# A change to a kernel

A Trainium2 kernel in Tile. Each change is traced through the code before it is run; then its result is given, and at the end why.

## The inputs

The reference program's inputs, by name, type and shape:

~~~text
x: float32 [4, 32, 128, 128]
L0_conv_norm1_w: float32 [1]
L0_conv_norm1_b: float32 [1]
L0_conv_Kcw: float32 [1, 32, 32, 17, 2]
L0_conv_Ksw: float32 [32, 1]
L0_conv_Qcw: float32 [1, 32, 32, 17, 2]
L0_conv_Qsw: float32 [32, 1]
L0_conv_Vcw: float32 [1, 32, 32, 17, 2]
L0_conv_Vsw: float32 [32, 1]
L0_conv_Pcw: float32 [32, 1, 64, 33, 2]
L0_conv_Psw: float32 [1, 32]
L0_conv_attn_w: float32 [1]
L0_conv_attn_b: float32 [1]
L0_conv_norm2_w: float32 [1]
L0_conv_norm2_b: float32 [1]
L0_conv_m0cw: float32 [1, 1, 64, 33, 2]
L0_conv_m0sw: float32 [1, 1]
L0_conv_m1cw: float32 [1, 1, 64, 33, 2]
L0_conv_m1sw: float32 [1, 1]
L0_conv_mon_w: float32 [1]
L0_conv_mon_b: float32 [1]
L1_attn_W1: float32 [256, 16]
L1_attn_b1: float32 [16]
L1_attn_w2: float32 [16, 1]
L1_attn_b2: float32 [1]
L1_ffn_router_w: float32 [128, 8]
L1_ffn_router_b: float32 [8]
L1_ffn_expert_w: float32 [8, 128, 128]
L1_ffn_expert_b: float32 [8, 128]
~~~

## The kernel

This version passes the check below. Parts that the changes do not touch are left out, as marked.

~~~python
import numpy as np
import concourse.bass as bass
import concourse.tile as tile
from concourse import mybir
from concourse.masks import make_identity
F32 = mybir.dt.float32
AF = mybir.ActivationFunctionType
ALU = mybir.AluOpType
AX = mybir.AxisListType
PSUM = bass.MemoryType.PSUM
P = 128
B, T, H, C = 4, 32, 128, 128
NH = 32
KX, KY = 64, 33
KA = 17
GI = 8
NPIX = H * C
A = 16
GROUP_SIZES = (6, 5, 5)
DSCALE = 128.0
NE = 8
IC = 1024
NB = IC // P
QC = 512
QB = QC // P
(N1W, N1B, AW, AB, N2W, N2B, MW, MB, S0, S1, B2) = range(11)
B1, W2, RB = 11, 27, 43
NSMALL = 51
def _constants():
    w = np.arange(P)
    kx = np.concatenate([np.arange(32), np.arange(-32, 0)])
    ky = np.arange(KY)
    th = 2 * np.pi / P
    c, s = np.cos(th * np.outer(w, kx)), np.sin(th * np.outer(w, kx))
    rows = np.concatenate([c, -s, s, c, -c, s], 1)
    inv_rows = np.concatenate(
        [np.concatenate([c.T, -s.T], 0), np.concatenate([s.T, c.T], 0)], 1
    )
    angle = th * np.outer(w, ky)
    cols = np.concatenate([np.cos(angle), -np.sin(angle)], 1) / NPIX
    twice = np.where(ky == 0, 1.0, 2.0)[:, None]
    inv_cols = np.concatenate([twice * np.cos(angle.T), -twice * np.sin(angle.T)], 0)
    p = np.arange(P)
    same = (p[:, None] % 32 == np.arange(32)[None, :]).astype(np.float64)
    block = (p[:, None] // 32 == np.arange(4)[None, :]).astype(np.float64)
    by_p = np.concatenate([rows, inv_rows, cols, same, block], 1)
    return by_p.astype(np.float32), inv_cols.astype(np.float32)
NCONST = 384 + 256 + 2 * KY + 32 + 4
def _signs():
    groups = []
    a = 0
    for m in GROUP_SIZES:
        s = np.zeros((A + 1, 2**m), np.float32)
        for n in range(2**m):
            for i in range(m):
                s[a + i, n] = -1.0 if n >> i & 1 else 1.0
# ... lines 57 to 63 stand in the diff
    nc.vector.tensor_scalar(ve, var, eps, None, ALU.add)
    nc.gpsimd.tensor_tensor(out, ve, nhalf.to_broadcast([P, n]), ALU.pow)
def layer0(tc, x, kcw, qcw, vcw, pcw, m0cw, m1cw, heads, small_row, by_p, inv_cols, x1):
    nc = tc.nc
    pools = [tc.tile_pool(name="l0_const", bufs=1), tc.tile_pool(name="l0_ps", bufs=2, space=PSUM)]
    const, ps = (p.__enter__() for p in pools)
    cst = const.tile([P, NCONST], F32, name="cst")
    nc.sync.dma_start(out=cst, in_=by_p)
    icol = const.tile([2 * KY, P], F32, name="icol")
    nc.sync.dma_start(out=icol, in_=inv_cols)
    row_1, row_i, row_m = (cst[:, i : i + 128] for i in (0, 128, 256))
    inv_re, inv_im = cst[:, 384:512], cst[:, 512:640]
    cols = cst[:, 640 : 640 + 2 * KY]
    same = cst[:, 640 + 2 * KY : 672 + 2 * KY]
    block = cst[:, 672 + 2 * KY : 676 + 2 * KY]
    par = const.tile([P, NSMALL], F32, name="par")
    nc.sync.dma_start(out=par, in_=small_row.partition_broadcast(P))
    ident = const.tile([P, P], F32, name="ident")
    make_identity(nc, ident)
    mean_w = const.tile([P, P], F32, name="mean_w")
    nc.vector.memset(mean_w, 1.0 / NPIX)
    nhalf = const.tile([P, 1], F32, name="nhalf")
    nc.vector.memset(nhalf, -0.5)
    mcw = []
    for name, src in (("m0cw", m0cw), ("m1cw", m1cw)):
        t = const.tile([P, KY, 2], F32, name=f"{name}_t")
        for half in range(2):
            nc.scalar.dma_start(out=t[half * KX : (half + 1) * KX], in_=src)
        mcw.append(t)
    w_re = const.tile([P, KA, NH], F32, name="w_re")
    w_im = const.tile([P, KA, NH], F32, name="w_im")
    qk = const.tile([NH, NH], F32, name="qk")
    g_re = const.tile([P, 9, P], F32, name="g_re")
    g_im = const.tile([P, 9, P], F32, name="g_im")
    hs = const.tile([NH, 4], F32, name="hs")
    nc.scalar.dma_start(out=hs, in_=heads)
    ks, qs, vs, psw = (hs[:, i : i + 1] for i in range(4))
    pv = const.tile([NH, 1], F32, name="pv")
    nc.vector.tensor_mul(pv, psw, vs)
    with tc.tile_pool(name="l0_prep", bufs=1) as prep:
        def padded(src, name):
            raw = prep.tile([NH, 32, KA, 2], F32, name=f"{name}_raw")
            nc.sync.dma_start(out=raw, in_=src)
            out = []
            for ri in range(2):
                t = prep.tile([NH, KX, KA], F32, name=f"{name}_{ri}")
# ... lines 110 to 114 left out
                op = ALU.add if ri == 0 else ALU.subtract
                nc.vector.tensor_tensor(t[:, 1:, 0], c0[:, 1:], c0[:, :0:-1], op)
                nc.vector.tensor_scalar(t[:, 1:, 0], t[:, 1:, 0], 0.5, None, ALU.mult)
                if ri == 1:
                    nc.vector.memset(t[:, 0:1, 0], 0.0)
                out.append(t)
# ... lines 121 to 124 left out
        nc.vector.tensor_scalar(k_re, k_re, ks, None, ALU.add)
        nc.vector.tensor_scalar(q_re, q_re, qs, None, ALU.add)
# ... lines 127 to 129 left out
        for part, (a, b, c, d, op) in enumerate(
            (
                (q_re, k_re, q_im, k_im, ALU.add),
                (q_im, k_re, q_re, k_im, ALU.subtract),
            )
        ):
# ... lines 136 to 138 left out
            for half in range(2):
                view = wd[:, :, half, :].rearrange("n y x -> n x y")
                nc.vector.tensor_scalar(view, t1, 128.0, None, ALU.mult)
            nc.vector.tensor_scalar(wd[:, 0], wd[:, 0], 0.5, None, ALU.mult)
            dst = (w_re, w_im)[part]
            for y0 in range(0, KA, 16):
                n = min(16, KA - y0)
                pt = ps.tile([P, 16, NH], F32, name="pt", tag="a")
                for y in range(n):
                    nc.tensor.transpose(
                        pt[:, y, :],
                        wd[:, y0 + y].rearrange("n h x -> n (h x)"),
                        ident[:NH, :NH],
                    )
                nc.vector.tensor_copy(dst[:, y0 : y0 + n], pt[:, :n])
        nc.vector.memset(w_re[96:97, 0], 0.0)
        qk1 = prep.tile([NH, 1], F32, name="qk1")
        nc.vector.tensor_scalar(qk1, qs, ks, 128.0, ALU.mult, ALU.mult)
        qkd = prep.tile([NH, NH], F32, name="qkd")
        nc.vector.tensor_scalar(qkd, ident[:NH, :NH], qk1, None, ALU.mult)
        ones_n = prep.tile([NH, NH], F32, name="ones_n")
        nc.vector.memset(ones_n, 1.0)
        pq = ps.tile([NH, NH], F32, name="pq", tag="a")
        nc.tensor.matmul(pq, ones_n, qkd, start=True, stop=True)
        nc.vector.tensor_copy(qk, pq)
        pw = prep.tile([NH, KX, KY, 2], F32, name="pw")
        nc.sync.dma_start(out=pw, in_=pcw)
        p1 = prep.tile([NH, KX, KA], F32, name="p1")
        nc.vector.tensor_scalar(p1, pw[:, :, :KA, 0], psw, None, ALU.add)
        gd = prep.tile([NH, KY, P], F32, name="gd")
        for ri, (b, d, op) in enumerate(
            ((v_re, v_im, ALU.subtract), (v_im, v_re, ALU.add))
        ):
            g = gd[:, :, :KX].rearrange("n y x -> n x y")
            nc.vector.tensor_scalar(g, pw[:, :, :, ri], vs, None, ALU.mult)
            nc.vector.tensor_mul(t1, p1, b)
            nc.vector.tensor_mul(t2, pw[:, :, :KA, 1], d)
            nc.vector.tensor_tensor(t1, t1, t2, op)
            nc.vector.tensor_tensor(g[:, :, :KA], g[:, :, :KA], t1, ALU.add)
            nc.vector.tensor_copy(gd[:, :, KX:], gd[:, :, :KX])
            dst = (g_re, g_im)[ri]
            for q in range(4):
                n = len(range(q, KY, 4))
                nc.sync.dma_start(
                    out=dst[32 * q : 32 * q + 32, :n, :], in_=gd[:, q::4, :]
                )
    work = [
        tc.tile_pool(name="l0_big", bufs=2),
        tc.tile_pool(name="l0_grp", bufs=2),
        tc.tile_pool(name="l0_small", bufs=4),
    ]
    big, grp, small = (p.__enter__() for p in work)
    pools += work
# ... lines 192 to 198 left out
    def image_means(src):
        n = src.shape[1]
        s = small.tile([P, n], F32, name="s", tag=f"s{n}")
        nc.vector.tensor_reduce(s, src, AX.X, ALU.add)
        m = ps.tile([P, n], F32, name="m", tag="stat")
        nc.tensor.matmul(m, mean_w, s, start=True, stop=True)
        return m
    def inorm(src, out, w=None, b=None):
        n = src.shape[1]
        full = [P, n, C]
        m = image_means(src)
        nc.vector.tensor_tensor(out, src, m.unsqueeze(2).to_broadcast(full), ALU.subtract)
        sq = grp.tile(full, F32, name="sq", tag="sq", bufs=2)
        nc.scalar.activation(sq, out, AF.Square)
        v = image_means(sq)
        r = small.tile([P, n], F32, name="r", tag="r")
        _inv_std(nc, small, r, v, 1e-5, nhalf)
        if w is not None:
            nc.vector.tensor_scalar(r, r, w, None, ALU.mult)
        nc.vector.tensor_mul(out, out, r.unsqueeze(2).to_broadcast(full))
        if b is not None:
            nc.scalar.activation(out, out, AF.Identity, bias=b)
    def transform(images, mirrored=None):
        z = grp.tile([P, 2, GI, KY], F32, name="z", tag="z", bufs=4)
        for k in range(0, GI, 4):
            pi = ps.tile([P, 4, P], F32, name="pi", tag="a")
            for j in range(4):
                nc.tensor.transpose(pi[:, j], images[k + j], ident)
            it = grp.tile([P, 4, P], F32, name="it", tag="z", bufs=4)
            evacuate(it, pi)
            pz = ps.tile([P, 4, 2, KY], F32, name="pz", tag="b")
            for j in range(4):
                nc.tensor.matmul(pz[:, j], it[:, j], cols, start=True, stop=True)
            evacuate(z[:, :, k : k + 4], pz.rearrange("w t r y -> w r t y"))
        px = ps.tile([P, GI, KY], F32, name="px", tag="a")
        nc.tensor.matmul(px, row_1, z[:, 0], start=True, stop=False)
        nc.tensor.matmul(px, row_i, z[:, 1], start=False, stop=True)
        pxi = ps.tile([P, GI, KY], F32, name="pxi", tag="b")
        nc.tensor.matmul(pxi, row_i, z[:, 0], start=True, stop=False)
        nc.tensor.matmul(pxi, row_m, z[:, 1], start=False, stop=True)
        if mirrored is not None:
            pm = ps.tile([P, GI], F32, name="pm", tag="stat")
            nc.tensor.matmul(pm, row_1, z[:, 0, :, KY - 1], start=True, stop=True)
            nc.vector.tensor_copy(mirrored, pm)
        return px, pxi
    def inverse(spec, take):
        v = grp.tile([P, GI, 2, KY], F32, name="v", tag="z", bufs=4)
        for ri, rows in enumerate((inv_re, inv_im)):
            pv2 = ps.tile([P, GI, KY], F32, name="pv2", tag="ab"[ri])
            nc.tensor.matmul(pv2, rows, spec, start=True, stop=True)
            evacuate(v[:, :, ri], pv2)
        for k in range(0, GI, 4):
            pt = ps.tile([2 * KY, 4, P], F32, name="pt", tag="a")
            for j in range(4):
                nc.tensor.transpose(pt[:, j], v[:, k + j].rearrange("w r y -> w (r y)"), ident)
            vt = grp.tile([2 * KY, 4, P], F32, name="vt", tag="z", bufs=4)
            evacuate(vt, pt)
            four = ps.tile([P, 4, C], F32, name="four", tag="b")
# ... lines 257 to 259 left out
    for b in range(B):
        xt = big.tile([P, T, C], F32, name=f"x_{b}", tag="x")
# ... lines 262 to 265 left out
        def group_mean(parts):
            tot = small.tile([P, 32], F32, name="tot", tag="tot")
            nc.vector.tensor_reduce(tot, parts.rearrange("p k g -> p g k"), AX.X, ALU.add)
            m = ps.tile([P, 32], F32, name="gm", tag="stat")
            nc.tensor.matmul(m, mean_w, tot, start=True, stop=True)
# ... lines 271 to 273 left out
        def over(t):
            return t.unsqueeze(2).unsqueeze(1).to_broadcast([P, GI, 32, 4])
        parts = small.tile([P, T // GI, 32], F32, name="parts", tag="parts")
        for k in range(T // GI):
            sl = xt[:, k * GI : (k + 1) * GI]
            nc.vector.tensor_reduce(
                parts[:, k], sl.rearrange("p h (g f) -> p g h f", f=4), AX.XY, ALU.add
            )
        gm = group_mean(parts)
        parts = small.tile([P, T // GI, 32], F32, name="parts", tag="parts")
        for k in range(T // GI):
            sl = slice(k * GI, (k + 1) * GI)
            nc.vector.tensor_tensor(grouped(y[:, sl]), grouped(xt[:, sl]), over(gm), ALU.subtract)
            sq = grp.tile([P, GI, C], F32, name="sq", tag="sq", bufs=2)
            nc.scalar.activation(sq, y[:, sl], AF.Square)
            nc.vector.tensor_reduce(
                parts[:, k], sq.rearrange("p h (g f) -> p g h f", f=4), AX.XY, ALU.add
            )
        gv = group_mean(parts)
        gr = small.tile([P, 32], F32, name="gr", tag="gr")
        _inv_std(nc, small, gr, gv, 1e-5, nhalf)
        xn = big.tile([P, C, T], F32, name=f"xn_{b}", tag="xn", bufs=1)
# ... lines 296 to 298 left out
        for g in range(0, T, GI):
            yg = y[:, g : g + GI]
            nc.vector.tensor_tensor(grouped(yg), grouped(yg), over(gr), ALU.mult)
            inorm(
                yg,
                xn[:, :, g : g + GI].rearrange("w c t -> w t c"),
                par[:, N1W : N1W + 1],
                par[:, N1B : N1B + 1],
            )
            i = slice(g, g + GI)
            px, pxi = transform([xn[:, :, g + t] for t in range(GI)], xs[:, i])
            nc.scalar.copy(xf[:, :, i], px.rearrange("p t y -> p y t"))
# ... lines 311 to 314 left out
        so = ps.tile([T, T], F32, name="so", tag="stat")
        xh = small.tile([P, T], F32, name="xh", tag="xh")
        nc.vector.tensor_scalar(xh, xs, 0.5, None, ALU.mult)
# ... lines 318 to 321 left out
        nc.vector.tensor_tensor(
            sod,
            ident[:T, :T].unsqueeze(2).to_broadcast([T, T, T]),
            so.unsqueeze(1).to_broadcast([T, T, T]),
            ALU.mult,
        )
        sc = ps.tile([NH, T, T], F32, name="sc", tag="sc", bufs=1)
        for yy in range(KA):
            xs_b = xf[:, yy].unsqueeze(1).to_broadcast(tt)
            pa = grp.tile(tt, F32, name="pa", tag="pr", bufs=3)
            nc.vector.tensor_tensor(pa, xf[:, yy].unsqueeze(2).to_broadcast(tt), xs_b, ALU.mult)
            pb = grp.tile(tt, F32, name="pb", tag="pr", bufs=3)
            nc.gpsimd.tensor_tensor(pb, xi[:, yy].unsqueeze(2).to_broadcast(tt), xs_b, ALU.mult)
            for wt, pp in ((w_re, pa), (w_im, pb)):
                for h in range(2):
                    th = slice(16 * h, 16 * h + 16)
                    nc.tensor.matmul(
                        sc[:, th],
                        wt[:, yy],
                        pp[:, th],
                        start=yy == 0 and wt is w_re,
                        stop=False,
                    )
        for h in range(2):
            th = slice(16 * h, 16 * h + 16)
# ... lines 347 to 350 left out
        mx = small.tile([NH, T], F32, name="mx", tag="mx")
        nc.vector.tensor_reduce(mx, sc, AX.X, ALU.max)
        nc.vector.tensor_tensor(ph, sc, mx.unsqueeze(2).to_broadcast(nn), ALU.subtract)
        nc.scalar.activation(ph, ph, AF.Exp)
        sm = small.tile([NH, T], F32, name="sm", tag="mx")
        nc.vector.tensor_reduce(sm, ph, AX.X, ALU.add)
        nc.vector.reciprocal(sm, sm)
        nc.vector.tensor_tensor(ph, ph, sm.unsqueeze(2).to_broadcast(nn), ALU.mult)
# ... lines 359 to 361 left out
        cp = small.tile([P, T], F32, name="cp", tag="cp")
        for h in range(2):
            th = slice(16 * h, 16 * h + 16)
            cm = ps.tile([P, 16, T], F32, name="cm", tag="a")
            nc.tensor.matmul(cm, pv.to_broadcast([NH, P]), pr[0:NH, th], start=True, stop=True)
            cd = grp.tile([P, 16, T], F32, name="cd", tag="z", bufs=4)
            nc.vector.tensor_tensor(
                cd, cm, same.unsqueeze(1).to_broadcast([P, 16, T]), ALU.mult
            )
            nc.vector.tensor_reduce(cp[:, th], cd, AX.X, ALU.add)
        bd = small.tile([P, 4, T], F32, name="bd", tag="bd", bufs=2)
        nc.vector.tensor_tensor(
            bd,
            block.unsqueeze(2).to_broadcast([P, 4, T]),
            cp.unsqueeze(1).to_broadcast([P, 4, T]),
            ALU.mult,
        )
        for c0 in range(0, C, 16):
            px = ps.tile([P, 4, P], F32, name="px", tag="a")
            for q in range(4):
                c1 = c0 + 4 * q
                nc.tensor.transpose(
                    px[:, q], xn[:, c1 : c1 + 4, :].rearrange("w c t -> w (c t)"), ident
                )
            xp = grp.tile([P, 4, P], F32, name="xp", tag="z", bufs=4)
            evacuate(xp, px)
            sk = ps.tile([P, 16, T], F32, name="sk", tag="b")
# ... lines 389 to 393 left out
            nc.vector.tensor_tensor(yv, yv, sk.rearrange("w c t -> w t c"), ALU.add)
        yf = big.tile([P, T, KY], F32, name=f"yf_{b}", tag="yf", bufs=1)
        for yy in range(KY):
            q, k = yy % 4, yy // 4
            pq = slice(32 * q, 32 * q + 32)
            for h in range(2):
                th = slice(16 * h, 16 * h + 16)
                mix = grp.tile([P, 2, 16, T], F32, name="mix", tag="pr", bufs=3)
                for ri, (gw, xx) in enumerate(((g_re, xf), (g_im, xi))):
                    mp = ps.tile([P, 16, T], F32, name="mp", tag="b" if ri else "a")
                    nc.tensor.matmul(mp, gw[pq, k, :], pr[pq, th], start=True, stop=True)
                    nc.vector.tensor_tensor(
                        mix[:, ri],
                        mp,
                        xx[:, yy].unsqueeze(1).to_broadcast([P, 16, T]),
                        ALU.mult,
                    )
                nc.vector.tensor_reduce(
                    yf[:, th, yy], mix.rearrange("p r t s -> p t r s"), AX.XY, ALU.add
                )
        for g in range(0, T, GI):
            yg = y[:, g : g + GI]
            full = [P, GI, C]
            def add_p(k, four):
                i = slice(g + k, g + k + 4)
                nc.vector.tensor_tensor(y[:, i], y[:, i], four, ALU.add)
            inverse(yf[:, g : g + GI], add_p)
            inorm(yg, yg, par[:, AW : AW + 1], par[:, AB : AB + 1])
            an = grp.tile(full, F32, name="an", tag="an", bufs=4)
            act = grp.tile(full, F32, name="act", tag="act", bufs=4)
            inorm(yg, an, par[:, N2W : N2W + 1], par[:, N2B : N2B + 1])
            for layer, (m, mo) in enumerate(((an, act), (act, an))):
                cw = mcw[layer]
                px, pxi = transform([m[:, t, :] for t in range(GI)])
                modes = [P, GI, KY]
                spec = grp.tile(modes, F32, name="spec", tag="spec")
                im = grp.tile(modes, F32, name="im", tag="z", bufs=4)
                for ri, (dst, src) in enumerate(((spec, px), (im, pxi))):
                    nc.vector.tensor_tensor(
                        dst, src, cw[:, :, ri].unsqueeze(1).to_broadcast(modes), ALU.mult
                    )
                nc.gpsimd.tensor_tensor(spec, spec, im, ALU.add)
                inverse(spec, lambda k, four: evacuate(mo[:, k : k + 4], four))
                inorm(mo, mo)
                skip = par[:, (S0, S1)[layer] : (S0, S1)[layer] + 1]
                nc.vector.scalar_tensor_tensor(
                    mo.rearrange("w t c -> w (t c)"),
                    m.rearrange("w t c -> w (t c)"),
                    skip,
                    mo.rearrange("w t c -> w (t c)"),
                    ALU.mult,
                    ALU.add,
                )
                if layer == 0:
                    nc.scalar.activation(mo, mo, AF.Gelu)
            inorm(an, an, par[:, MW : MW + 1], par[:, MB : MB + 1])
            xg = xt[:, g : g + GI]
            nc.gpsimd.tensor_tensor(xg, xg, yg, ALU.add)
            nc.vector.tensor_tensor(xg, xg, an, ALU.add)
            nc.sync.dma_start(out=x1[b, g : g + GI].rearrange("t w c -> w t c"), in_=xg)
    for p in reversed(pools):
        p.__exit__(None, None, None)
def layer1(tc, x1, w1t_in, signs, vec17, expert_w, expert_b, router_w, small_row, out):
    nc = tc.nc
    nblk = T
    pools = [
# ... lines 460 to 466 stand in the diff
    tc.keep_in_program_order(nc.scalar.preload_act_table_set("natural_log_exp_and_others"))
    ident = const.tile([P, P], F32, name="ident1")
    make_identity(nc, ident)
    par = const.tile([P, NSMALL], F32, name="par1")
    nc.sync.dma_start(out=par, in_=small_row.partition_broadcast(P))
    nhalf = const.tile([P, 1], F32, name="nhalf1")
    nc.vector.memset(nhalf, -0.5)
    wr = const.tile([P, NE], F32, name="wr")
    nc.sync.dma_start(out=wr, in_=router_w)
    we = const.tile([P, NE, C], F32, name="we")
    nc.scalar.dma_start(out=we, in_=expert_w.rearrange("e d c -> d e c"))
    ebd = const.tile([NB * NE, NB, C], F32, name="ebd")
    nc.gpsimd.memset(ebd, 0.0)
    for k in range(NB):
        nc.scalar.dma_start(out=ebd[k * NE : (k + 1) * NE, k], in_=expert_b)
    later = const.tile([P, P], F32, name="later")
    nc.gpsimd.memset(later, 1.0)
    nc.gpsimd.affine_select(
        out=later,
        in_=later,
        compare_op=ALU.is_gt,
        fill=0.0,
        base=0,
        pattern=[[1, P]],
        channel_multiplier=-1,
    )
# ... lines 493 to 669 stand in the diff
        for h in range(2):
            last = i0 + h * QB + QB - 1
            for jb in range(last + 1):
                units.append((c, h, jb, max(0, jb - (i0 + h * QB)) * P, jb == last))
# ... lines 674 to 714 stand in the diff
        if jb == 0:
# ... lines 716 to 785 stand in the diff
    import concourse.bacc as bacc
    from concourse.bass_utils import run_bass_kernel_spmd
    l0 = {k[8:]: np.asarray(v) for k, v in inputs.items() if k.startswith("L0_conv_")}
    l1 = {k[3:]: np.asarray(v) for k, v in inputs.items() if k.startswith("L1_")}
    by_p, inv_cols = _constants()
    row = [l0[k] for k in ("norm1_w", "norm1_b", "attn_w", "attn_b", "norm2_w", "norm2_b")]
    row += [l0["mon_w"], l0["mon_b"], l0["m0sw"], l0["m1sw"], l1["attn_b2"]]
    row += [l1["attn_b1"], l1["attn_w2"], l1["ffn_router_b"]]
    heads = [l0["Ksw"], l0["Qsw"], l0["Vsw"], l0["Psw"].reshape(NH, 1)]
    arrays = {
        "x": np.asarray(inputs["x"]),
        "kcw": l0["Kcw"][0],
        "qcw": l0["Qcw"][0],
        "vcw": l0["Vcw"][0],
        "pcw": l0["Pcw"][:, 0],
        "m0cw": l0["m0cw"][0, 0],
        "m1cw": l0["m1cw"][0, 0],
        "heads": np.concatenate(heads, 1),
        "small_row": np.concatenate([r.reshape(-1) for r in row]),
        "by_p": by_p,
        "inv_cols": inv_cols,
        "w1t": np.transpose(l1["attn_W1"].reshape(2, P, A), (2, 0, 1)),
        "signs": _signs(),
        "vec17": np.stack(
            [
                np.concatenate([l1["attn_b1"].reshape(-1), np.zeros(1, np.float32)]),
                np.concatenate([l1["attn_w2"].reshape(-1), l1["attn_b2"].reshape(-1)]),
            ],
            1,
        ),
# ... lines 816 to 819 left out
    arrays = {f"in_{k}": np.ascontiguousarray(v) for k, v in arrays.items()}
# ... lines 821 to 825 left out
    out = nc.dram_tensor("out", (B, T, H, C), F32, kind="ExternalOutput").ap()
    with tile.TileContext(nc) as tc, tc.tile_pool(
        name="dram", bufs=1, space=bass.MemoryType.DRAM
    ) as dram:
        x1 = dram.tile([B, T, H, C], F32, name="x1")
# ... lines 831 to 836 left out
        layer1(
            tc,
            x1,
            *(t[k] for k in ("w1t", "signs", "vec17", "expert_w", "expert_b", "router_w", "small_row")),
# ... lines 841 to 844 left out
~~~

## The check

Each version is built for the chip and then run in the instruction-level simulator with its race detector on. The run must end, and the outputs must be finite and agree with the reference within bounds. A version can fail by a data race, a semaphore race, a deadlock, NaN or inf, wrong values, a read of memory that it has not written, or a refusal by the build. The simulator fills memory that was never written with NaN and refuses most reads of bytes that still belong to an earlier tile. Tile gives a tile its slot at its first write; tiles of one tag take their slots in the order in which the code first writes them, while other ready work may be reordered; a deadlock over slots is found when the kernel is built.

## Change 1, to the kernel above

~~~diff
--- before.py
+++ after.py
@@ -57,7 +57,7 @@
         groups.append(s)
         a += m
     groups[0][A] = 1.0
-    return np.concatenate([groups[0], groups[0], *groups[1:], *groups[1:]], 1)
+    return np.concatenate(groups, 1)
 def _inv_std(nc, small, out, var, eps, nhalf):
     n = out.shape[1]
     ve = small.tile([P, n], F32, name="ve", tag=f"ve{n}")
@@ -460,7 +460,7 @@
         tc.tile_pool(name="l1_const", bufs=1),
         tc.tile_pool(name="l1_keys", bufs=2),
         tc.tile_pool(name="l1_work", bufs=2),
-        tc.tile_pool(name="l1_small", bufs=3),
+        tc.tile_pool(name="l1_small", bufs=2),
         tc.tile_pool(name="l1_ps", bufs=1, space=PSUM),
     ]
     const, keys, work, small, ps = (p.__enter__() for p in pools)
@@ -493,177 +493,177 @@
     rank = const.tile([P, NE], F32, name="rank")
     for e in range(NE):
         nc.vector.memset(rank[:, e : e + 1], float(NE - e))
+    centre = const.tile([P, P + 1], F32, name="centre")
+    nc.vector.tensor_scalar(centre[:, :P], ident, 1.0 / C, None, ALU.subtract)
+    nc.vector.memset(centre[:, P:], 1.0 / C)
     def misc(name):
         return ps.tile([P, 512], F32, name=name, tag="m")
-    sg = const.tile([A + 1, 2 * P], F32, name="sg")
+    sg = const.tile([A + 1, P], F32, name="sg")
     nc.sync.dma_start(out=sg, in_=signs)
     w1t = const.tile([A, 2, P], F32, name="w1t")
     nc.sync.dma_start(out=w1t, in_=w1t_in)
     v17 = const.tile([A + 1, 2], F32, name="v17")
     nc.sync.dma_start(out=v17, in_=vec17)
-    mq, mk, kbias, kmul = [], [], [], []
-    for n in range(2):
-        cols = slice(n * P, (n + 1) * P)
-        for s, dst in ((0, mq), (1, mk)):
-            pm = misc("pm")
-            nc.tensor.matmul(pm[:, :P], w1t[:, s], sg[:A, cols], start=True, stop=True)
-            dst.append(const.tile([P, P], F32, name=f"m{s}{n}"))
-            nc.vector.tensor_copy(dst[n], pm[:, :P])
-        pv = misc("pv")
-        nc.tensor.matmul(pv[:, :2], sg[:, cols], v17, start=True, stop=True)
-        sgv = const.tile([P, 2], F32, name=f"sgv{n}")
-        nc.vector.tensor_copy(sgv, pv[:, :2])
-        kbias.append(sgv[:, 0:1])
-        kmul.append(const.tile([P, 1], F32, name=f"kmul{n}"))
-        nc.vector.tensor_scalar(kmul[n], sgv[:, 1:2], 1.0 / DSCALE, None, ALU.mult)
-    def layer_norm(src, dst):
-        full = [P, NB, C]
-        s = small.tile([P, NB], F32, name="s", tag="ln_s")
-        nc.vector.tensor_reduce(s, src, AX.X, ALU.add)
-        nc.vector.tensor_scalar(s, s, 1.0 / C, None, ALU.mult)
-        d = work.tile(full, F32, name="d", tag="ln_d", bufs=1)
-        nc.vector.tensor_tensor(d, src, s.unsqueeze(2).to_broadcast(full), ALU.subtract)
-        sq = work.tile(full, F32, name="sq", tag="ln_sq", bufs=1)
-        nc.gpsimd.tensor_tensor(sq, d, d, ALU.mult)
-        v = small.tile([P, NB], F32, name="v", tag="ln_s")
-        nc.vector.tensor_reduce(v, sq, AX.X, ALU.add)
-        nc.vector.tensor_scalar(v, v, 1.0 / C, None, ALU.mult)
+    mq, mk = (const.tile([P, P], F32, name=n) for n in ("mq", "mk"))
+    for s, dst in ((0, mq), (1, mk)):
+        pm = misc("pm")
+        nc.tensor.matmul(pm[:, :P], w1t[:, s], sg[:A], start=True, stop=True)
+        nc.vector.tensor_copy(dst, pm[:, :P])
+    pv = misc("pv")
+    nc.tensor.matmul(pv[:, :2], sg, v17, start=True, stop=True)
+    sgv = const.tile([P, 2], F32, name="sgv")
+    nc.vector.tensor_copy(sgv, pv[:, :2])
+    kbias = sgv[:, 0:1]
+    kmul = const.tile([P, 1], F32, name="kmul")
+    nc.vector.tensor_scalar(kmul, sgv[:, 1:2], 1.0 / DSCALE, None, ALU.mult)
+    def norm_pieces(src, dst):
+        st = small.tile([P, NB, 6], F32, name="st", tag="ln_st")
+        mv = small.tile([P, NB, 2], F32, name="mv", tag="ln_mv")
         r = small.tile([P, NB], F32, name="r", tag="ln_r")
-        _inv_std(nc, small, r, v, 1e-5, nhalf)
-        nc.vector.tensor_tensor(dst, d, r.unsqueeze(2).to_broadcast(full), ALU.mult)
-    def transposed(src):
-        xt = work.tile([P, IC], F32, name="xt", tag="xt")
-        for k in range(0, NB, 4):
-            pt = misc("pt")
-            for j in range(4):
-                nc.tensor.transpose(pt[:, j * P : (j + 1) * P], src[:, k + j, :], ident)
-            nc.vector.tensor_copy(xt[:, k * P : (k + 4) * P], pt)
-        return xt
+        def stats(k0):
+            for k in range(k0, k0 + 4):
+                nc.vector.bn_stats(st[:, k], src[:, k])
+        def scale():
+            for k in range(NB):
+                nc.vector.bn_aggr(mv[:, k], st[:, k])
+            _inv_std(nc, small, r, mv[:, :, 1], 1e-5, nhalf)
+        def apply(k0):
+            for k in range(k0, k0 + 4):
+                nc.vector.tensor_scalar(
+                    dst[:, k], src[:, k], mv[:, k, 0:1], r[:, k : k + 1], ALU.subtract, ALU.mult
+                )
+        return [
+            (False, lambda: stats(0)),
+            (False, lambda: stats(4)),
+            (False, scale),
+            (False, lambda: apply(0)),
+            (False, lambda: apply(4)),
+        ]
+    def transpose_half(src, xt, h):
+        pt = misc("pt")
+        for j in range(4):
+            nc.tensor.transpose(pt[:, j * P : (j + 1) * P], src[:, 4 * h + j, :], ident)
+        nc.vector.tensor_copy(xt[:, h * 512 : (h + 1) * 512], pt)
     def prepare(b, i0, own):
-        kx, km = own
-        xc = work.tile([P, NB, C], F32, name="xc", tag="xc", bufs=3)
+        kx, ke, kf = own
+        xc = work.tile([P, NB, C], F32, name="xc", tag="xc", bufs=5)
         nc.sync.dma_start(out=xc, in_=x1[b, i0 : i0 + NB].rearrange("t w c -> w t c"))
         xn = work.tile([P, NB, C], F32, name="xn", tag="xn", bufs=1)
-        layer_norm(xc, xn)
-        nc.gpsimd.tensor_scalar(kx[:, i0 : i0 + NB], xn, 1.0, None, ALU.add)
-        xt = transposed(xn)
-        qm = []
-        for n in range(2):
-            qm.append(work.tile([P, IC], F32, name=f"qm{n}", tag=f"qm{n}"))
-            for h in range(2):
-                c = slice(h * 512, (h + 1) * 512)
-                i = slice(i0 * P + h * 512, i0 * P + (h + 1) * 512)
-                for m, dst, bias in ((mk[n], km[n][:, i], kbias[n]), (mq[n], qm[n][:, c], 0.0)):
-                    pz = misc("pz")
-                    nc.tensor.matmul(pz, m, xt[:, c], start=True, stop=True)
-                    nc.scalar.activation(dst, pz, AF.Exp, bias=bias)
-                second = km[n][64:, i]
-                nc.vector.tensor_scalar(second, second, kmul[n][64:], None, ALU.mult)
-        return xc, qm
+        xt = work.tile([P, IC], F32, name="xt", tag="xt", bufs=1)
+        qe, qf = (work.tile([P, IC], F32, name=n, tag=n) for n in ("qe", "qf"))
+        def exchange(dst, src):
+            nc.sync.dma_start(out=dst[:64], in_=src[64:])
+            nc.sync.dma_start(out=dst[64:], in_=src[:64])
+        def plus_one():
+            nc.gpsimd.tensor_scalar(kx[:, i0 : i0 + NB], xn, 1.0, None, ALU.add)
+        def as_keys(h):
+            i = slice(i0 * P + h * 512, i0 * P + (h + 1) * 512)
+            pz = misc("pz")
+            nc.tensor.matmul(pz, mk, xt[:, h * 512 : (h + 1) * 512], start=True, stop=True)
+            nc.scalar.activation(ke[:, i], pz, AF.Exp, bias=kbias)
+            ks = work.tile([P, 512], F32, name="ks", tag="ks", bufs=1)
+            nc.vector.tensor_scalar(ks, ke[:, i], kmul, None, ALU.mult)
+            exchange(kf[:, i], ks)
+        def as_queries(h):
+            i = slice(h * 512, (h + 1) * 512)
+            pz = misc("pz")
+            nc.tensor.matmul(pz, mq, xt[:, i], start=True, stop=True)
+            nc.scalar.activation(qe[:, i], pz, AF.Exp)
+            exchange(qf[:, i], qe[:, i])
+        norm = norm_pieces(xc, xn)
+        pieces = [(False, lambda: None)] * 2 + norm[:4]
+        pieces.append((True, lambda: (norm[4][1](), transpose_half(xn, xt, 0))))
+        pieces.append((True, lambda: (plus_one(), transpose_half(xn, xt, 1))))
+        for h in range(2):
+            pieces.append((True, lambda h=h: as_keys(h)))
+            pieces.append((True, lambda h=h: as_queries(h)))
+        return xc, (qe, qf), pieces
     def finish(b, i0, xc, att):
-        full = [P, NB, C]
-        at = work.tile(full, F32, name="at", tag="at", bufs=1)
-        for h in range(2):
-            pa = misc("pa")
-            for k in range(QB):
-                nc.tensor.transpose(
-                    pa[:, k * P : (k + 1) * P], att[h][:, k * P : (k + 1) * P], ident
-                )
-            pk = pa.rearrange("p (k c) -> p k c", c=C)
-            den = small.tile([P, QB], F32, name="den", tag="den")
-            nc.vector.tensor_reduce(den, pk, AX.X, ALU.add)
-            nc.vector.tensor_scalar(den, den, 1.0 / C, None, ALU.mult)
-            rden = small.tile([P, QB], F32, name="rden", tag="rden")
-            nc.vector.tensor_scalar(rden, den, 1e-10, None, ALU.add)
-            nc.vector.reciprocal(rden, rden)
-            for k in range(QB):
-                nc.vector.tensor_scalar(
-                    at[:, h * QB + k],
-                    pk[:, k],
-                    den[:, k : k + 1],
-                    rden[:, k : k + 1],
-                    ALU.subtract,
-                    ALU.mult,
-                )
-        nc.gpsimd.tensor_tensor(xc, xc, at, ALU.add)
-        x2 = work.tile(full, F32, name="x2", tag="xn", bufs=1)
-        layer_norm(xc, x2)
-        x2t = transposed(x2)
         fe = [P, NB, NE]
         def over_e(t):
             return t.unsqueeze(2).to_broadcast(fe)
         def stat(tag):
-            return small.tile([P, NB], F32, name=tag, tag=tag)
-        pl = misc("pl")[:, : NB * NE].rearrange("p (k e) -> p k e", e=NE)
-        for k in range(NB):
-            nc.tensor.matmul(pl[:, k], x2t[:, k * P : (k + 1) * P], wr, start=True, stop=True)
-        pb = small.tile(fe, F32, name="pb", tag="pb")
-        nc.vector.tensor_tensor(
-            pb, pl, par[:, RB : RB + NE].unsqueeze(1).to_broadcast(fe), ALU.add
+            return small.tile([P, NB], F32, name=tag, tag=tag, bufs=1)
+        def attention(k0):
+            pa = misc("pa")[:, : 2 * (C + 1)].rearrange("p (k c) -> p k c", c=C + 1)
+            for k in range(2):
+                q = (k0 + k) % QB * P
+                nc.tensor.matmul(
+                    pa[:, k], att[(k0 + k) // QB][:, q : q + P], centre, start=True, stop=True
+                )
+            rden = small.tile([P, 2, 1], F32, name="rden", tag="rden")
+            nc.vector.tensor_scalar(rden, pa[:, :, C:], 1e-10, None, ALU.add)
+            nc.vector.reciprocal(rden, rden)
+            for k in range(2):
+                nc.vector.scalar_tensor_tensor(
+                    xc[:, k0 + k], pa[:, k, :C], rden[:, k], xc[:, k0 + k], ALU.mult, ALU.add
+                )
+        x2 = work.tile([P, NB, C], F32, name="x2", tag="x2", bufs=1)
+        x2t = work.tile([P, IC], F32, name="x2t", tag="x2t", bufs=1)
+        pb, hot1, hot2, v, wgt = (
+            small.tile(fe, F32, name=n, tag=n, bufs=1) for n in ("pb", "hot1", "hot2", "hot_v", "wgt")
         )
-        mx = stat("mx")
-        nc.vector.tensor_reduce(mx, pb, AX.X, ALU.max)
-        nc.vector.tensor_tensor(pb, pb, over_e(mx), ALU.subtract)
-        nc.scalar.activation(pb, pb, AF.Exp)
-        sm = stat("sm")
-        nc.vector.tensor_reduce(sm, pb, AX.X, ALU.add)
-        nc.vector.reciprocal(sm, sm)
-        nc.vector.tensor_tensor(pb, pb, over_e(sm), ALU.mult)
-        hot, top = [], []
-        for n in range(2):
-            t = stat(f"top{n}")
-            nc.vector.tensor_reduce(t, pb, AX.X, ALU.max)
-            v = small.tile(fe, F32, name="v", tag="hot_v")
-            nc.vector.tensor_tensor(v, pb, over_e(t), ALU.is_equal)
+        top1, top2, vm, w1 = (stat(n) for n in ("top1", "top2", "vm", "w1"))
+        wt = small.tile([NB * NE, P], F32, name="wt", tag="wt", bufs=1)
+        def logits():
+            pl = misc("pl")[:, : NB * NE].rearrange("p (k e) -> p k e", e=NE)
+            for k in range(NB):
+                nc.tensor.matmul(pl[:, k], x2t[:, k * P : (k + 1) * P], wr, start=True, stop=True)
+            nc.vector.tensor_tensor(
+                pb, pl, par[:, RB : RB + NE].unsqueeze(1).to_broadcast(fe), ALU.add
+            )
+        def greatest(top, hot):
+            nc.vector.tensor_reduce(top, pb, AX.X, ALU.max)
+            nc.vector.tensor_tensor(v, pb, over_e(top), ALU.is_equal)
             nc.vector.tensor_tensor(v, v, rank.unsqueeze(1).to_broadcast(fe), ALU.mult)
-            vm = stat("vm")
             nc.vector.tensor_reduce(vm, v, AX.X, ALU.max)
-            h = small.tile(fe, F32, name="h", tag=f"hot{n}")
-            nc.vector.tensor_tensor(h, v, over_e(vm), ALU.is_equal)
-            if n == 0:
-                nc.vector.scalar_tensor_tensor(pb, h, -2.0, pb, ALU.mult, ALU.add)
-            hot.append(h)
-            top.append(t)
-        tot = stat("tot")
-        nc.vector.tensor_add(tot, top[0], top[1])
-        nc.vector.reciprocal(tot, tot)
-        for h, t in zip(hot, top):
-            nc.vector.tensor_mul(t, t, tot)
-            nc.vector.tensor_tensor(h, h, over_e(t), ALU.mult)
-        wgt = small.tile(fe, F32, name="wgt", tag="wgt")
-        nc.vector.tensor_add(wgt, hot[0], hot[1])
-        pw = misc("pw")[: NB * NE, :P]
-        nc.tensor.transpose(pw, wgt.rearrange("p k e -> p (k e)"), ident)
-        wt = small.tile([NB * NE, P], F32, name="wt", tag="wt", bufs=1)
-        nc.vector.tensor_copy(wt, pw)
-        for k0 in range(0, NB, 4):
+            nc.vector.tensor_tensor(hot, v, over_e(vm), ALU.is_equal)
+        def first():
+            greatest(top1, hot1)
+            nc.vector.scalar_tensor_tensor(pb, hot1, -1e30, pb, ALU.mult, ALU.add)
+        def second():
+            greatest(top2, hot2)
+            nc.vector.tensor_tensor(top2, top2, top1, ALU.subtract)
+            nc.scalar.activation(top2, top2, AF.Exp)
+        def weights():
+            nc.vector.tensor_scalar(w1, top2, 1.0, None, ALU.add)
+            nc.vector.reciprocal(w1, w1)
+            nc.vector.tensor_tensor(top2, top2, w1, ALU.mult)
+            nc.vector.tensor_tensor(hot1, hot1, over_e(w1), ALU.mult)
+            nc.vector.tensor_tensor(hot2, hot2, over_e(top2), ALU.mult)
+            nc.vector.tensor_add(wgt, hot1, hot2)
+        def weights_t():
+            pw = misc("pw")[: NB * NE, :P]
+            nc.tensor.transpose(pw, wgt.rearrange("p k e -> p (k e)"), ident)
+            nc.vector.tensor_copy(wt, pw)
+        def biases(k0):
             pe = misc("pe").rearrange("p (k c) -> p k c", c=C)
             nc.tensor.matmul(pe, wt, ebd[:, k0 : k0 + 4], start=True, stop=True)
             nc.vector.tensor_tensor(xc[:, k0 : k0 + 4], xc[:, k0 : k0 + 4], pe, ALU.add)
-        for k in range(NB):
-            xe = work.tile([P, NE, C], F32, name="xe", tag="ln_sq", bufs=1)
-            for e0 in range(0, NE, 4):
-                px = misc("px").rearrange("p (e c) -> p e c", c=C)
-                nc.tensor.matmul(
-                    px, x2t[:, k * P : (k + 1) * P], we[:, e0 : e0 + 4], start=True, stop=True
-                )
-                nc.vector.tensor_tensor(
-                    xe[:, e0 : e0 + 4],
-                    px,
-                    wgt[:, k, e0 : e0 + 4].unsqueeze(2).to_broadcast([P, 4, C]),
-                    ALU.mult,
-                )
-            nc.gpsimd.tensor_tensor(xe[:, 0:4], xe[:, 0:4], xe[:, 4:8], ALU.add)
-            nc.gpsimd.tensor_tensor(xe[:, 0:2], xe[:, 0:2], xe[:, 2:4], ALU.add)
+        def experts(k, e0):
+            px = misc("px").rearrange("p (e c) -> p e c", c=C)
+            nc.tensor.matmul(
+                px, x2t[:, k * P : (k + 1) * P], we[:, e0 : e0 + 4], start=True, stop=True
+            )
+            xe = work.tile([P, 4, C], F32, name="xe", tag="xe")
+            nc.vector.tensor_tensor(
+                xe, px, wgt[:, k, e0 : e0 + 4].unsqueeze(2).to_broadcast([P, 4, C]), ALU.mult
+            )
+            nc.vector.tensor_tensor(xe[:, 0:2], xe[:, 0:2], xe[:, 2:4], ALU.add)
             nc.gpsimd.tensor_tensor(xe[:, 0], xe[:, 0], xe[:, 1], ALU.add)
             nc.gpsimd.tensor_tensor(xc[:, k], xc[:, k], xe[:, 0], ALU.add)
-        nc.scalar.dma_start(out=out[b, i0 : i0 + NB].rearrange("t w c -> w t c"), in_=xc)
-    def begin(b, i0, own):
-        if i0 == 0:
-            kx = keys.tile([P, nblk, C], F32, name=f"kx_{b}", tag="kx")
-            km = [keys.tile([P, nblk * P], F32, name=f"km{n}_{b}", tag=f"km{n}") for n in range(2)]
-            own = (kx, km)
-        return (own, *prepare(b, i0, own))
+            if k == NB - 1 and e0:
+                nc.sync.dma_start(out=out[b, i0 : i0 + NB].rearrange("t w c -> w t c"), in_=xc)
+        pieces = [(True, lambda k=k: attention(k)) for k in range(0, NB, 2)]
+        pieces += norm_pieces(xc, x2)
+        pieces += [(True, lambda h=h: transpose_half(x2, x2t, h)) for h in range(2)]
+        pieces += [(True, logits), (False, first), (False, second), (False, weights)]
+        pieces += [(True, weights_t)]
+        pieces += [(True, lambda k=k: biases(k)) for k in range(0, NB, 4)]
+        pieces += [
+            (True, lambda k=k, e=e: experts(k, e)) for k in range(NB) for e in range(0, NE, 4)
+        ]
+        return pieces
     chunks = [(b, i0) for b in range(B) for i0 in range(0, nblk, NB)]
     units = []
     for c, (b, i0) in enumerate(chunks):
@@ -674,41 +674,43 @@
     state = {}
     sums = {}
     live = {}
-    order = {}
-    def in_order(engine, ins):
-        if engine in order:
-            tc.add_manual_dep(
-                ins.ins,
-                order[engine].ins.name,
-                mybir.DependencyInfo(mybir.DependencyClass.NoSync, mybir.DependencyReason.DATA),
-                reason="order",
-            )
-        order[engine] = ins
+    def begin(c):
+        b, i0 = chunks[c]
+        if i0 == 0:
+            own = (keys.tile([P, nblk, C], F32, name=f"kx_{b}", tag="kx"),) + tuple(
+                keys.tile([P, nblk * P], F32, name=f"{n}_{b}", tag=n) for n in ("ke", "kf")
+            )
+        else:
+            own = state[c - 1][0]
+        xc, qs, pieces = prepare(b, i0, own)
+        state[c] = (own, xc, qs)
+        return pieces
     def operands(u, part):
         c, h, jb, lo, _ = units[u]
-        (_, km), _, qm = state[c]
+        k, q = state[c][0][1 + part], state[c][2][part]
         j = slice(jb * P, (jb + 1) * P)
         i = slice(h * QC + lo, (h + 1) * QC)
-        r0 = 64 * part
-        yield 0, km[0][r0 : r0 + 64, j], qm[0][r0 : r0 + 64, i]
-        for g in range(2):
-            r = r0 + 32 * g
-            yield 1 + g, km[1][r : r + 32, j], qm[1][r : r + 32, i]
+        for g, r0, n in ((0, 0, 64), (1, 64, 32), (2, 96, 32)):
+            r0 = (r0 + 64 * part) % P
+            yield g, k[r0 : r0 + n, j], q[r0 : r0 + n, i]
     def products(u):
         todo = []
         if u < len(units):
-            live[u, "d"] = ps.tile([P, 3, 512], F32, name="d", tag="d")
-            todo.append([(live[u, "d"], u, *o) for o in operands(u, 0)])
-        if u > 0:
-            live[u - 1, "n"] = ps.tile([P, 3, 512], F32, name="n", tag="n")
-            todo.append([(live[u - 1, "n"], u - 1, *o) for o in operands(u - 1, 1)])
+            d = ps.tile([P, 3, 512], F32, name="d", tag="d")
+            live[u, "d"] = d
+            todo.append([(d[:, g, units[u][3] :], g, k, q) for g, k, q in operands(u, 0)])
+        if 0 <= u - 1 < len(units):
+            n = ps.tile([P, 1, 512], F32, name="n0", tag="n0"), ps.tile(
+                [P, 2, 512], F32, name="n1", tag="n1"
+            )
+            live[u - 1, "n"] = n
+            dst = (n[0][:, 0], n[1][:, 0], n[1][:, 1])
+            todo.append([(dst[g][:, units[u - 1][3] :], g, k, q) for g, k, q in operands(u - 1, 1)])
         for groups in ((0,), (1, 2)):
             for part in todo:
-                for dst, v, g, kk, qq in part:
+                for o, g, k, q in part:
                     if g in groups:
-                        lo = units[v][3]
-                        ins = nc.tensor.matmul(dst[:, g, lo:], kk, qq, start=True, stop=True)
-                        in_order("PE", ins)
+                        nc.tensor.matmul(o, k, q, start=True, stop=True)
     def attend(u):
         c, h, jb, lo, is_last = units[u]
         kx = state[c][0][0]
@@ -716,70 +718,78 @@
             sums[c, h] = ps.tile([P, 512], F32, name="po", tag="o")
         po = sums[c, h]
         e = live.pop((u, "e"))
-        ins = nc.tensor.matmul(
+        nc.tensor.matmul(
             po[:, lo:], kx[:, jb], e[:, lo:], start=jb == 0, stop=is_last, skip_group_check=True
         )
-        in_order("PE", ins)
         if is_last:
-            att = work.tile([P, QC], F32, name="att", tag="att", bufs=4)
+            att = work.tile([P, QC], F32, name="att", tag="att", bufs=5)
             nc.vector.tensor_copy(att, po)
             sums[c, h] = att
-            if h == 1:
-                return c
-        return None
-    state[0] = begin(*chunks[0], None)
-    done = None
-    for u in range(len(units) + 4):
-        products_due = u <= len(units)
-        if products_due:
+    starts = []
+    u0 = 0
+    for c in range(1, len(chunks)):
+        starts.append((max(0, u0 - 4), c))
+        u0 += sum(1 for v in units if v[0] == c - 1)
+    for _, piece in begin(0):
+        piece()
+    todo, ending = [], []
+    with tc.manual_schedule():
+        for u in range(len(units) + 4):
             products(u)
-        if u < len(units):
-            lo = units[u][3]
-            r = work.tile([P, 3, QC], F32, name="r", tag="r", bufs=3)
-            live[u, "r"] = r
-            d = live.pop((u, "d"))
-            in_order(
-                "ACT",
-                nc.scalar.activation(r[:, :, lo:], d[:, :, lo:], AF.Ln, scale=1.0 / DSCALE),
-            )
-        if 0 <= u - 1 < len(units):
-            v = u - 1
-            lo = units[v][3]
-            r, n = live.pop((v, "r")), live.pop((v, "n"))
-            for g in (slice(0, 1), slice(1, 3)):
-                nc.vector.tensor_tensor(r[:, g, lo:], n[:, g, lo:], r[:, g, lo:], ALU.mult)
-            e = work.tile([P, QC], F32, name="e", tag="e", bufs=5)
-            live[v, "e"] = e
-            nc.gpsimd.tensor_tensor(e[:, lo:], r[:, 0, lo:], r[:, 1, lo:], ALU.add)
-            nc.gpsimd.tensor_tensor(e[:, lo:], e[:, lo:], r[:, 2, lo:], ALU.add)
-        if u < len(units):
-            lo = units[u][3]
-            r = live[u, "r"]
-            in_order(
-                "ACT", nc.scalar.activation(r[:, :, lo:], r[:, :, lo:], AF.Exp, scale=-1.0)
-            )
-        if 0 <= u - 2 < len(units):
-            v = u - 2
-            c, h, jb, lo, _ = units[v]
-            e = live[v, "e"]
-            in_order("ACT", nc.scalar.activation(e[:, lo:], e[:, lo:], AF.Exp))
-            if jb >= chunks[c][1] + h * QB:
-                nc.gpsimd.tensor_tensor(e[:, lo : lo + P], e[:, lo : lo + P], later, ALU.mult)
-        if 0 <= u - 4 < len(units):
-            c = attend(u - 4)
-            if c is not None:
-                done = (c, u)
-        if done is not None and u == done[1] + 1:
-            c = done[0]
-            finish(*chunks[c], state[c][1], [sums[c, h] for h in range(2)])
-            done = None
-        if u < len(units) and units[u][1] == 1 and units[u][2] == 2:
-            c = units[u][0] + 1
-            if c < len(chunks):
-                state[c] = begin(*chunks[c], state[c - 1][0])
-    if done is not None:
-        c = done[0]
-        finish(*chunks[c], state[c][1], [sums[c, h] for h in range(2)])
+            if u < len(units):
+                lo = units[u][3]
+                r = work.tile([P, 3, QC], F32, name="r", tag="r", bufs=3)
+                live[u, "r"] = r
+                d = live.pop((u, "d"))
+                nc.scalar.activation(r[:, :, lo:], d[:, :, lo:], AF.Ln, scale=1.0 / DSCALE)
+            if 0 <= u - 1 < len(units):
+                v = u - 1
+                lo = units[v][3]
+                r, n = live.pop((v, "r")), live.pop((v, "n"))
+                for g, part in ((slice(0, 1), n[0]), (slice(1, 3), n[1])):
+                    nc.vector.tensor_tensor(r[:, g, lo:], part[:, :, lo:], r[:, g, lo:], ALU.mult)
+                e = work.tile([P, QC], F32, name="e", tag="e", bufs=5)
+                live[v, "e"] = e
+                nc.gpsimd.tensor_tensor(e[:, lo:], r[:, 0, lo:], r[:, 1, lo:], ALU.add)
+                nc.gpsimd.tensor_tensor(e[:, lo:], e[:, lo:], r[:, 2, lo:], ALU.add)
+            if u < len(units):
+                lo = units[u][3]
+                r = live[u, "r"]
+                nc.scalar.activation(r[:, :, lo:], r[:, :, lo:], AF.Exp, scale=-1.0)
+            if 0 <= u - 2 < len(units):
+                c, h, jb, lo, _ = units[u - 2]
+                e = live[u - 2, "e"]
+                nc.scalar.activation(e[:, lo:], e[:, lo:], AF.Exp)
+                if jb >= chunks[c][1] + h * QB:
+                    nc.gpsimd.tensor_tensor(e[:, lo : lo + P], e[:, lo : lo + P], later, ALU.mult)
+            if 0 <= u - 4 < len(units):
+                attend(u - 4)
+                c, h, _, _, is_last = units[u - 4]
+                if is_last and h == 1:
+                    ending.append(c)
+            if starts and u >= starts[0][0] and not todo:
+                todo = begin(starts.pop(0)[1])
+            if ending and not isinstance(ending[0], list):
+                c = ending[0]
+                ending[0] = finish(*chunks[c], state[c][1], [sums[c, h] for h in range(2)])
+            uses_pe = False
+            if todo:
+                uses_pe, piece = todo.pop(0)
+                piece()
+            for _ in range(2 if len(ending) > 1 else 1):
+                if ending and ending[0] and not (uses_pe and ending[0][0][0]):
+                    pe, piece = ending[0].pop(0)
+                    uses_pe = uses_pe or pe
+                    piece()
+                    if not ending[0]:
+                        ending.pop(0)
+                        break
+        while ending:
+            if not isinstance(ending[0], list):
+                c = ending[0]
+                ending[0] = finish(*chunks[c], state[c][1], [sums[c, h] for h in range(2)])
+            for _, piece in ending.pop(0):
+                piece()
     for p in reversed(pools):
         p.__exit__(None, None, None)
 def kernel(**inputs):
~~~

### Trace

1. The hunks in order.
- `_signs` returns each group once.
- Pool `l1_small` goes from 3 bufs to 2.
- `centre` [128,129] is added; `mq`, `mk`, `sgv` and `kmul` become single tiles.
- `layer_norm` becomes `norm_pieces` with `bn_stats`/`bn_aggr`.
- `prepare` and `finish` return lists of pieces. New tags in `l1_keys` and `l1_work` are ke, kf, qe, qf, ks, x2, x2t, xe; bufs are xc 5, att 5, xt 1.
- `operands` and `products` split `n` into `n0` and `n1`.
- The main loop runs under `tc.manual_schedule()`, with `starts`, `todo` and `ending`; the `in_order` edges go.

2. Sign layout. Sizes 6, 5, 5 give 64+32+32 = 128 columns, matching `sg` [17,128]. Row A is one only in group 0, so column 1 of `sgv` carries b2 once. `ke` has group 0 on rows 0-63, group 1 on 64-95 and group 2 on 96-127. `kf[:64]=ks[64:]` and `kf[64:]=ks[:64]`, and the queries swap alike. In `operands`, part 1 uses `(r0 + 64) % P`: group 0 at 64, group 1 at 0, group 2 at 32. These are the swapped places, and all starts are multiples of 32. The `kmul` factor sits only on `kf`, so the denominator stays unscaled. The algebra holds.

3. PSUM banks. m 1, d 3, n0 1, n1 2, o 1 make 8, all at one buf. Do two row tiles meet in one bank? d0 uses rows 0-63 and n0 rows 64-127, in different banks; d1, d2 and the two columns of n1 also have a bank each. The Trainium skill's PSUM page makes different row tiles in one bank the danger; no bank here receives two between evacuations. For the next unit, `d` is rewritten only after Ln has read it, which Tile tracks.

4. The attention centring. `pa` is 2*129 = 258 columns of a 512-column bank. With lhsT = att (c by query) and rhs = identity - 1/C plus a column 1/C, the output is att minus its mean, then the mean. `rden` [P,2,1] takes `pa[:, :, C:]` of the same shape. `scalar_tensor_tensor` has one PSUM tensor and one SBUF tensor, which the PSUM page allows. The second `start=True` clears bits of a finished single matmul, and no data, so nothing is lost.

5. Norm. `bn_stats` on 128 elements gives six numbers, and `bn_aggr` gives mean and variance; `mv[:, :, 1]` is [P,8], as `_inv_std` needs. All eight k are written before `scale`. `apply` computes (src-mean)*r, as before.

6. Router. The old code normalised two softmax probabilities. The new one has e = exp(l2-l1), w1 = 1/(1+e) and w2 = e*w1, which is the same ratio. The mask `hot1*-1e30+pb` is finite, and where hot1 is 0 pb stays.

7. Units per chunk in one b: 4+8=12, 12+16=28, 20+24=44, 28+32=60, so 144 per b. `starts` is (0,1), (8,2), (36,3), (80,4), (140,5), (152,6), and so on. A preparation has 2+4+2+4 = 12 pieces, one per trip. Chunk 1: trips 0 to 11; `products(12)` first reads it, after its last piece. Chunk 2 waits for `not todo`, runs 12 to 23, and is first read at 40. Chunk 5 runs 140 to 151 and is first read at 156. No read precedes its write.

8. Slots under fixed order: does a first write come before an old tile's last use? qe/qf (2): chunk 2 writes at trip 21, and chunk 0's last n product is at trip 12. Chunk 3: 45 against 40. Chunk 5: 149 against 144. Chunk 6: 161 against 156. Keys (2): b=2 is prepared from 224, while b=0 is last attended at trip 147. e (5): e(u-1) replaces e(u-6), attended at trip u-2. r (3) and the single d, n0, n1 are consumed within the trip or the next. No cycle there.

9. Finish. Its 34 pieces are 4+5+2+4+1+2+16. Chunk 3 ends at trip 147, but preparation 5 uses PE in 146-151, so attention starts at 152 and is through at 155. att (5) then holds 3h0, 3h1 and 4h0 (written at 151): three. Chunk 4 ends at 159, giving two entries and two pieces per trip. xc (5): chunk 6 loads at 152 and needs chunk 1's slot; chunk 1 ended at trip 43, with over a hundred trips for 34 pieces. x2, x2t, hot and wt are single, but only `ending[0]` is ever expanded, so finishes follow one another. ln_st, ln_mv and ln_r (2) serve one finish and one preparation at most.

10. Can `ending[0]` be the integer 0, or be indexed as an integer? It is expanded just above the piece loop, and `break` follows each `ending.pop(0)`. The tail loop expands and drains the rest. Each `misc` tile is read out within its piece, so tag m cannot interlock.

11. Space, bytes per partition with 32-byte padding.
- const: ident 512, par 224, nhalf 32, wr 32, we 4096, ebd 4096, later 512, rank 32, centre 544, sg 512, w1t 1024, v17 32, mq and mk 1024, sgv and kmul 64: 12736.
- keys: 3*16384*2 = 98304.
- work: xc 20480, xn 4096, xt 4096, qe/qf 16384, ks 2048, x2 and x2t 8192, xe 4096, att 10240, r 18432, e 10240: 98304.
- small: st 384, mv 128, r 64, ve 64, rden 64, five of 256 = 1280, four of 32 = 128, wt 512: 2624.

The total is 211968. The SBUF page gives about 208 KiB usable, so about 850 bytes remain. It fits, narrowly; the exact ceiling is only approximate there.

12. Removed order edges. PE and ACT order came from `in_order`; manual scheduling replaces it, and data dependencies remain tracked by Tile. The `exchange` DMAs cross partitions SBUF to SBUF through tiles Tile sees, and `ks` (1) is rewritten only after its two reads. GpSimd touches only SBUF tiles.

13. Weighing. No fault is certain. The riskiest new access is the early write of `qe`/`qf` into two slots, closed by the four-trip lead in `max(0, u0 - 4)` and the piece index 9. The residual risk is the margin of about 850 bytes, a build refusal if the ceiling is lower. The forecast is a pass.

Verdict before the run: it passes the check (chance of passing: 79 in 100).

### Result

The version passed the check. It also gave the right result on a Trainium2 chip.

## Why change 1 passed

A near version deadlocked:

~~~text
DeadlockException: Deadlock detected!
Tile xc_13927 (needed by I-13928, InstDMACopy from kernel.py::550) is waiting for a slot of tag 'xc' (without tag= or offset=, a tile's tag is its name) of pool 'l1_work' (bufs=4); all of that tag's slots are held by xc_10057, xc_11236, xc_12806, xc_13136.
Tile px_14024 (needed by I-14025, InstMatmult from kernel.py::645) is waiting for a slot of tag 'm' of pool 'l1_ps' (bufs=1); all of that tag's slots are held by px_13993.
If the tiles on a line above must be live at the same time, raise bufs= for their tag or give some of them another tag.
  line 837, in kernel: with tile.TileContext(nc) as tc, tc.tile_pool(
~~~

From that version to this one:

~~~diff
--- before.py
+++ after.py
@@ -461,5 +461,5 @@
         tc.tile_pool(name="l1_keys", bufs=2),
         tc.tile_pool(name="l1_work", bufs=2),
-        tc.tile_pool(name="l1_small", bufs=3),
+        tc.tile_pool(name="l1_small", bufs=2),
         tc.tile_pool(name="l1_ps", bufs=1, space=PSUM),
     ]
@@ -547,5 +547,5 @@
     def prepare(b, i0, own):
         kx, ke, kf = own
-        xc = work.tile([P, NB, C], F32, name="xc", tag="xc", bufs=4)
+        xc = work.tile([P, NB, C], F32, name="xc", tag="xc", bufs=5)
         nc.sync.dma_start(out=xc, in_=x1[b, i0 : i0 + NB].rearrange("t w c -> w t c"))
         xn = work.tile([P, NB, C], F32, name="xn", tag="xn", bufs=1)
@@ -584,5 +584,5 @@
             return t.unsqueeze(2).to_broadcast(fe)
         def stat(tag):
-            return small.tile([P, NB], F32, name=tag, tag=tag)
+            return small.tile([P, NB], F32, name=tag, tag=tag, bufs=1)
         def attention(k0):
             pa = misc("pa")[:, : 2 * (C + 1)].rearrange("p (k c) -> p k c", c=C + 1)
@@ -602,5 +602,5 @@
         x2t = work.tile([P, IC], F32, name="x2t", tag="x2t", bufs=1)
         pb, hot1, hot2, v, wgt = (
-            small.tile(fe, F32, name=n, tag=n) for n in ("pb", "hot1", "hot2", "hot_v", "wgt")
+            small.tile(fe, F32, name=n, tag=n, bufs=1) for n in ("pb", "hot1", "hot2", "hot_v", "wgt")
         )
         top1, top2, vm, w1 = (stat(n) for n in ("top1", "top2", "vm", "w1"))
@@ -646,5 +646,5 @@
                 px, x2t[:, k * P : (k + 1) * P], we[:, e0 : e0 + 4], start=True, stop=True
             )
-            xe = work.tile([P, 4, C], F32, name="xe", tag="xe", bufs=3)
+            xe = work.tile([P, 4, C], F32, name="xe", tag="xe")
             nc.vector.tensor_tensor(
                 xe, px, wgt[:, k, e0 : e0 + 4].unsqueeze(2).to_broadcast([P, 4, C]), ALU.mult
@@ -723,5 +723,5 @@
         )
         if is_last:
-            att = work.tile([P, QC], F32, name="att", tag="att", bufs=4)
+            att = work.tile([P, QC], F32, name="att", tag="att", bufs=5)
             nc.vector.tensor_copy(att, po)
             sums[c, h] = att
~~~

The tightest place is the count of live `xc` tiles at trip 180, where chunk 7 begins. `xc` is first written by the load in `prepare` and last read by the store of the last `experts` piece. Chunk 3 ends at 147, but preparation 5 uses PE on 146-151, so its attention runs on 152-155. Preparation 6 blocks its PE pieces on 158-163. Experts run from 171; preparation 7 takes PE on 186-191, so the last piece falls on 192. At 180 chunks 3, 4, 5 and 6 are all unfinished, and chunk 7 needs a fifth slot. `tag="xc", bufs=5` gives it. The hand recount of later boundaries also peaks at five.

The near version had `bufs=4`. Its message shows `xc_13927` waiting with four holders, which likely are chunks 3-6. The second line, `px_14024` behind `px_13993` on tag `m`, likely is the consequence: under `tc.manual_schedule()` the `bn_stats` of chunk 7 precede the later `px` evacuations on VectorE, and chunk 3's store follows the waiting load on `nc.sync`. The slot can then never come free. The deciding rule, slots held until the last access, comes from the message and Tile's slot allocation.

The trace in hindsight. The forecast was right, but the deciding count was not made. Step 9 tested `xc` only at "chunk 6 loads at 152 and needs chunk 1's slot", which is true; chunk 7 at 180 needs chunk 2's slot while 3 to 6 are live. Its "two entries and two pieces per trip" is too generous: the test `not (uses_pe and ending[0][0][0])` lets only one piece that uses PE run in a trip, so chunk 3's experts go one to a trip and are still running at 180.

Step 13 is false: "The riskiest new access is the early write of `qe`/`qf`". Those writes trail the last reads by five trips or more at the boundaries step 8 lists, while `xc` has no spare slot at 180.

Step 11's sum recounts to 211968; the run settles that it fits. Step 12 guessed that manual scheduling replaces the removed edges; the pass supports this.

To carry over. When preparation and finishing are cut into pieces under a manual schedule, count each long-lived tag's live tiles at every chunk start, including the trips where a finish is held back because another piece uses PE.
